# DLRM tower: five one-hot tables instead of seven, loads moved to the sync queue in pieces, a split pick accumulation, and one uniform loop over the batch tiles

A Trainium2 kernel in raw Bass, reviewed for correctness before it was run.

## The reference

~~~python
import numpy as np
import jax
import jax.numpy as jnp
def _softmax(x, axis=-1):
    return jax.nn.softmax(x, axis=axis)
def _gelu(x):
    return jax.nn.gelu(x, approximate=True)
def _silu(x):
    return jax.nn.silu(x)
def _sigmoid(x):
    return jax.nn.sigmoid(x)
def _layernorm(x, axis=-1, eps=1e-05):
    m = jnp.mean(x, axis=axis, keepdims=True)
    v = jnp.var(x, axis=axis, keepdims=True)
    return (x - m) / jnp.sqrt(v + eps)
def _scatter_add(tgt, idx, src, axis=0):
    return tgt.at[idx].add(src)
def _segment_sum(src, seg, n):
    return jax.ops.segment_sum(src, seg, n)
kernel_name = 'mk_dlrm_tower_d1_rec_r8_c0591b'
def setup_inputs(seed: int=0):
    np.random.seed(seed)
    _w = jnp.asarray
    def _rec_inputs():
        import jax
        import jax.numpy as jnp
        _tk = jax.random.key(seed)
        ids = jnp.stack([jax.random.randint(jax.random.fold_in(_tk, 200 + f), (512,), 0, v, jnp.int32) for f, v in enumerate([125000, 1000, 1000, 12500, 1000, 1000, 12500, 1250, 12500, 12500, 12500, 1000, 1250, 1000, 1000, 12500, 1000, 12500, 1250, 12500, 12500, 1250, 1000, 1000, 1000, 1000])], axis=1)
        tbl_0 = 0.05 * jax.random.normal(jax.random.fold_in(_tk, 500 + 0), (125000, 128), jnp.float32)
        tbl_1 = 0.05 * jax.random.normal(jax.random.fold_in(_tk, 500 + 1), (1000, 128), jnp.float32)
        tbl_2 = 0.05 * jax.random.normal(jax.random.fold_in(_tk, 500 + 2), (1000, 128), jnp.float32)
        tbl_3 = 0.05 * jax.random.normal(jax.random.fold_in(_tk, 500 + 3), (12500, 128), jnp.float32)
        tbl_4 = 0.05 * jax.random.normal(jax.random.fold_in(_tk, 500 + 4), (1000, 128), jnp.float32)
        tbl_5 = 0.05 * jax.random.normal(jax.random.fold_in(_tk, 500 + 5), (1000, 128), jnp.float32)
        tbl_6 = 0.05 * jax.random.normal(jax.random.fold_in(_tk, 500 + 6), (12500, 128), jnp.float32)
        tbl_7 = 0.05 * jax.random.normal(jax.random.fold_in(_tk, 500 + 7), (1250, 128), jnp.float32)
        tbl_8 = 0.05 * jax.random.normal(jax.random.fold_in(_tk, 500 + 8), (12500, 128), jnp.float32)
        tbl_9 = 0.05 * jax.random.normal(jax.random.fold_in(_tk, 500 + 9), (12500, 128), jnp.float32)
        tbl_10 = 0.05 * jax.random.normal(jax.random.fold_in(_tk, 500 + 10), (12500, 128), jnp.float32)
        tbl_11 = 0.05 * jax.random.normal(jax.random.fold_in(_tk, 500 + 11), (1000, 128), jnp.float32)
        tbl_12 = 0.05 * jax.random.normal(jax.random.fold_in(_tk, 500 + 12), (1250, 128), jnp.float32)
        tbl_13 = 0.05 * jax.random.normal(jax.random.fold_in(_tk, 500 + 13), (1000, 128), jnp.float32)
        tbl_14 = 0.05 * jax.random.normal(jax.random.fold_in(_tk, 500 + 14), (1000, 128), jnp.float32)
        tbl_15 = 0.05 * jax.random.normal(jax.random.fold_in(_tk, 500 + 15), (12500, 128), jnp.float32)
        tbl_16 = 0.05 * jax.random.normal(jax.random.fold_in(_tk, 500 + 16), (1000, 128), jnp.float32)
        tbl_17 = 0.05 * jax.random.normal(jax.random.fold_in(_tk, 500 + 17), (12500, 128), jnp.float32)
        tbl_18 = 0.05 * jax.random.normal(jax.random.fold_in(_tk, 500 + 18), (1250, 128), jnp.float32)
        tbl_19 = 0.05 * jax.random.normal(jax.random.fold_in(_tk, 500 + 19), (12500, 128), jnp.float32)
        tbl_20 = 0.05 * jax.random.normal(jax.random.fold_in(_tk, 500 + 20), (12500, 128), jnp.float32)
        tbl_21 = 0.05 * jax.random.normal(jax.random.fold_in(_tk, 500 + 21), (1250, 128), jnp.float32)
        tbl_22 = 0.05 * jax.random.normal(jax.random.fold_in(_tk, 500 + 22), (1000, 128), jnp.float32)
        tbl_23 = 0.05 * jax.random.normal(jax.random.fold_in(_tk, 500 + 23), (1000, 128), jnp.float32)
        tbl_24 = 0.05 * jax.random.normal(jax.random.fold_in(_tk, 500 + 24), (1000, 128), jnp.float32)
        tbl_25 = 0.05 * jax.random.normal(jax.random.fold_in(_tk, 500 + 25), (1000, 128), jnp.float32)
        _rk = jax.random.fold_in(_tk, 7)
        r_bottom_output = -0.000520686 + 1.00062 * jax.random.normal(jax.random.fold_in(_rk, 101), (512, 128), jnp.float32)
        W_top1 = 0.0456912 * jax.random.normal(jax.random.fold_in(_tk, 801), (479, 512), jnp.float32)
        W_top2 = 0.0441942 * jax.random.normal(jax.random.fold_in(_tk, 802), (512, 256), jnp.float32)
        W_top3 = 0.0625 * jax.random.normal(jax.random.fold_in(_tk, 803), (256, 1), jnp.float32)
        b_top1 = jnp.zeros((512,), jnp.float32)
        b_top2 = jnp.zeros((256,), jnp.float32)
        return (r_bottom_output, ids, tbl_0, tbl_1, tbl_2, tbl_3, tbl_4, tbl_5, tbl_6, tbl_7, tbl_8, tbl_9, tbl_10, tbl_11, tbl_12, tbl_13, tbl_14, tbl_15, tbl_16, tbl_17, tbl_18, tbl_19, tbl_20, tbl_21, tbl_22, tbl_23, tbl_24, tbl_25, W_top1, b_top1, W_top2, b_top2, W_top3)
    r_bottom_output, ids, tbl_0, tbl_1, tbl_2, tbl_3, tbl_4, tbl_5, tbl_6, tbl_7, tbl_8, tbl_9, tbl_10, tbl_11, tbl_12, tbl_13, tbl_14, tbl_15, tbl_16, tbl_17, tbl_18, tbl_19, tbl_20, tbl_21, tbl_22, tbl_23, tbl_24, tbl_25, W_top1, b_top1, W_top2, b_top2, W_top3 = _rec_inputs()
    def _L0_rec_setup():
        import jax, jax.numpy as jnp
        import numpy as np
        NUM_FEATURES = 27
        _TRIU_I, _TRIU_J = np.triu_indices(NUM_FEATURES, k=1)
        key = jax.random.key(seed)
        k1, k2 = jax.random.split(key)
        bottom_output = jax.random.normal(k1, (2048, 128), dtype=jnp.float32)
        embeddings = jax.random.normal(k2, (2048, 26, 128), dtype=jnp.float32)
        return {'bottom_output': bottom_output, 'embeddings': embeddings}
    _L0_rec_all = _L0_rec_setup()
    _L0_rec_in = {k: v for k, v in _L0_rec_all.items() if k in ()}
    del _L0_rec_all
    return {'r_bottom_output': r_bottom_output, 'ids': ids, 'tbl_0': tbl_0, 'tbl_1': tbl_1, 'tbl_2': tbl_2, 'tbl_3': tbl_3, 'tbl_4': tbl_4, 'tbl_5': tbl_5, 'tbl_6': tbl_6, 'tbl_7': tbl_7, 'tbl_8': tbl_8, 'tbl_9': tbl_9, 'tbl_10': tbl_10, 'tbl_11': tbl_11, 'tbl_12': tbl_12, 'tbl_13': tbl_13, 'tbl_14': tbl_14, 'tbl_15': tbl_15, 'tbl_16': tbl_16, 'tbl_17': tbl_17, 'tbl_18': tbl_18, 'tbl_19': tbl_19, 'tbl_20': tbl_20, 'tbl_21': tbl_21, 'tbl_22': tbl_22, 'tbl_23': tbl_23, 'tbl_24': tbl_24, 'tbl_25': tbl_25, 'W_top1': W_top1, 'b_top1': b_top1, 'W_top2': W_top2, 'b_top2': b_top2, 'W_top3': W_top3}
def reference(r_bottom_output, ids, tbl_0, tbl_1, tbl_2, tbl_3, tbl_4, tbl_5, tbl_6, tbl_7, tbl_8, tbl_9, tbl_10, tbl_11, tbl_12, tbl_13, tbl_14, tbl_15, tbl_16, tbl_17, tbl_18, tbl_19, tbl_20, tbl_21, tbl_22, tbl_23, tbl_24, tbl_25, W_top1, b_top1, W_top2, b_top2, W_top3):
    import jax
    import jax.numpy as jnp
    def _L0_rec_ref(bottom_output, embeddings):
        import jax, jax.numpy as jnp
        import numpy as np
        NUM_FEATURES = 27
        _TRIU_I, _TRIU_J = np.triu_indices(NUM_FEATURES, k=1)
        all_emb = jnp.concatenate([bottom_output[:, None, :], embeddings], axis=1)
        gram = jnp.einsum('bfd,bgd->bfg', all_emb, all_emb)
        return gram[:, _TRIU_I, _TRIU_J]
    e = jnp.stack([tbl_0[ids[:, 0]], tbl_1[ids[:, 1]], tbl_2[ids[:, 2]], tbl_3[ids[:, 3]], tbl_4[ids[:, 4]], tbl_5[ids[:, 5]], tbl_6[ids[:, 6]], tbl_7[ids[:, 7]], tbl_8[ids[:, 8]], tbl_9[ids[:, 9]], tbl_10[ids[:, 10]], tbl_11[ids[:, 11]], tbl_12[ids[:, 12]], tbl_13[ids[:, 13]], tbl_14[ids[:, 14]], tbl_15[ids[:, 15]], tbl_16[ids[:, 16]], tbl_17[ids[:, 17]], tbl_18[ids[:, 18]], tbl_19[ids[:, 19]], tbl_20[ids[:, 20]], tbl_21[ids[:, 21]], tbl_22[ids[:, 22]], tbl_23[ids[:, 23]], tbl_24[ids[:, 24]], tbl_25[ids[:, 25]]], axis=1)
    z = _L0_rec_ref(r_bottom_output, e)
    z = z.reshape(z.shape[0], -1)
    h = jnp.concatenate([z, r_bottom_output], axis=1)
    h = jnp.maximum(h @ W_top1 + b_top1, 0.0)
    h = jnp.maximum(h @ W_top2 + b_top2, 0.0)
    y = h @ W_top3
    return y
_drawn_inputs = setup_inputs
def setup_inputs(seed=0):
    import zlib
    import numpy as np
    out = dict(_drawn_inputs(seed))
    spreads = {'b_top1': (0.0, 0.1), 'b_top2': (0.0, 0.1)}
    factors = {}
    for name, (base, spread) in spreads.items():
        noise = np.random.default_rng([zlib.crc32(name.encode()), seed]).standard_normal(out[name].shape)
        drawn = base * np.exp(spread * noise) if base else spread * noise
        out[name] = jnp.asarray(drawn.astype(out[name].dtype))
    for name, factor in factors.items():
        out[name] = (out[name] * factor).astype(out[name].dtype)
    return out
~~~

## The kernel before

This version passed the check below.

~~~python
import concourse.bass as bass
from concourse import mybir
from contextlib import ExitStack
BATCH, DIM, TABLES = 512, 128, 26
FEATURES = TABLES + 1
SLOTS = 32
TILE = 128
TILES = BATCH // TILE
HID1, HID2 = 512, 256
TURN = 4
COLS = FEATURES - 1
STRIPS = 4
CHUNKS = -(-COLS // STRIPS)
SPG = 4
BGROUPS = 8
BATCHES = TILE // SPG // BGROUPS
PICKED = [1, 2, 4, 5, 11, 13, 14]
PICKS = len(PICKED)
GATHERED = [f for f in range(TABLES) if f not in PICKED]
ORDER = PICKED + GATHERED
PICK_ROWS = 1000
RPP = -(-PICK_ROWS // 128)
FIRST_G = 1 + PICKS
LATE = STRIPS * (CHUNKS - 1)
TURNS = [list(range(i, min(i + TURN, LATE + 1))) for i in range(FIRST_G, LATE + 1, TURN)]
TURNS.append(list(range(LATE + 1, FEATURES)))
LCOLS = FEATURES - 1 - LATE
NT = len(TURNS)
EVEN, ODD = (NT + 1) // 2, NT // 2
LAST_ROWS = 96
OPENING_PE, OPENING_DVE, OPENING_ACT = [], [], []
for _i in range(max(PICKS, NT + 2)):
    if _i < PICKS:
        OPENING_PE.append(("pick", _i))
        OPENING_DVE.append(("pick", _i))
        OPENING_ACT.append(("high", _i))
    if _i == 0:
        OPENING_DVE.append(("bottom", 0))
    if 1 <= _i <= NT:
        OPENING_PE.append(("turn", _i - 1))
    if 1 <= _i <= PICKS:
        OPENING_ACT.append(("out", _i - 1))
    if 2 <= _i <= NT + 1:
        (OPENING_ACT if _i % 2 else OPENING_DVE).append(("turn", _i - 2))
if PICKS == max(PICKS, NT + 2):
    OPENING_ACT.append(("out", PICKS - 1))
def strip_columns(j, last_chunk):
    return sum(1 for q in range(CHUNKS if last_chunk else CHUNKS - 1) if 1 + STRIPS * q + j <= COLS)
def dlrm_tower(nc, bottom, ids, picked_ids, picked, tables, w1, w2, b2, w3, out):
    f32, f32r, i32 = mybir.dt.float32, mybir.dt.float32r, mybir.dt.int32
    ALU, ACT = mybir.AluOpType, mybir.ActivationFunctionType
    with ExitStack() as ctx:
        def sb(name, shape, dt=f32):
            return ctx.enter_context(nc.sbuf_tensor(name, shape, dt))
        def ps(name, shape):
            return ctx.enter_context(nc.psum_tensor(name, shape, f32))
        def sem(name):
            return ctx.enter_context(nc.semaphore(name))
        ids_all = sb("ids_all", [128, TILES, TABLES], i32)
        ids_wide = sb("ids_wide", [128, PICKS, BATCH], i32)
        row_int = sb("row_int", [128, RPP], i32)
        row_of = sb("row_of", [128, RPP])
        table_raw = [sb(f"table_raw{i}", [128, RPP, DIM]) for i in range(2)]
        table_hi = [sb(f"table_hi{i}", [128, RPP, DIM], f32r) for i in range(2)]
        table_lo = [sb(f"table_lo{i}", [128, RPP, DIM], f32r) for i in range(2)]
        onehot = [sb(f"onehot{i}", [128, RPP, BATCH], f32r) for i in range(2)]
        picks = sb("picks", [128, PICKS, BATCH])
        bottom_rows = sb("bottom_rows", [128, TILES, DIM])
        bottom_t = sb("bottom_t", [128, BATCH])
        rows = sb("rows", [128, FEATURES - FIRST_G, DIM])
        features = sb("features", [128, TILE, SLOTS])
        pairs = sb("pairs", [128, CHUNKS, TILE])
        ident = sb("ident", [128, 128])
        w1_sb = sb("w1_sb", [128, CHUNKS + 1, HID1])
        w2_sb = sb("w2_sb", [128, HID1 // 128, HID2])
        b2_sb = sb("b2_sb", [128, HID2 // 128])
        w3_sb = sb("w3_sb", [128, HID2 // 128])
        h1 = sb("h1", [128, HID1 // 128, TILE])
        h2 = sb("h2", [128, HID2 // 128, TILE])
        y_sb = sb("y_sb", [1, BATCH])
        turn_ps = [ps(f"turn_ps{i}", [128, TURN, TILE]) for i in range(2)]
        prod_ps = [ps(f"prod_ps{i}", [128, BGROUPS, 128]) for i in range(2)]
        h1_ps = ps("h1_ps", [128, HID1 // 128, TILE])
        h2_ps = ps("h2_ps", [128, 4, TILE])
        pick_ps = [h1_ps, h2_ps]
        late_ps = prod_ps[0][:, 0:TILE * LCOLS // 128, :].rearrange("p a (m c) -> p (a m) c", c=SPG * LCOLS)
        ids_in = sem("ids_in")
        wide_in = sem("wide_in")
        table_in = [sem(f"table_in{i}") for i in range(2)]
        bottom_in = sem("bottom_in")
        w1_in = sem("w1_in")
        mlp_in = sem("mlp_in")
        rows_in = [sem(f"rows_in{g}") for g in range(NT)]
        ident_zero = sem("ident_zero")
        ident_ready = sem("ident_ready")
        row_int_ready = sem("row_int_ready")
        row_of_ready = sem("row_of_ready")
        hi_ready = sem("hi_ready")
        lo_ready = sem("lo_ready")
        onehot_ready = sem("onehot_ready")
        picked_done = sem("picked_done")
        picks_ready = sem("picks_ready")
        pads_ready = sem("pads_ready")
        bottom_turned = sem("bottom_turned")
        bottom_ready = sem("bottom_ready")
        turned = sem("turned")
        feat_dve = sem("feat_dve")
        feat_act = sem("feat_act")
        static_put = sem("static_put")
        prods_done = sem("prods_done")
        pairs_dve = sem("pairs_dve")
        pairs_act = sem("pairs_act")
        h1_done = sem("h1_done")
        h1_ready = sem("h1_ready")
        h2_done = sem("h2_done")
        h2_ready = sem("h2_ready")
        y_done = sem("y_done")
        y_ready = sem("y_ready")
        out_done = sem("out_done")
        block = ctx.enter_context(nc.Block())
        @block.sync
        def _(sp):
            sp.dma_start(ids_all[:], ids).then_inc(ids_in, 16)
            sp.dma_start(table_raw[0][:], picked[0]).then_inc(table_in[0], 16)
            sp.dma_start(table_raw[1][:], picked[1]).then_inc(table_in[1], 16)
            sp.dma_start(bottom_rows[:], bottom.rearrange("(t p) d -> p t d", p=TILE)).then_inc(bottom_in, 16)
            for i in range(2, PICKS):
                sp.wait_ge(lo_ready, i - 1)
                sp.wait_ge(hi_ready, i - 1)
                sp.dma_start(table_raw[i % 2][:], picked[i]).then_inc(table_in[i % 2], 16)
            sp.wait_ge(y_ready, TILES)
            sp.dma_start(out.rearrange("b n -> n b"), y_sb[:]).then_inc(out_done, 16)
            sp.wait_ge(out_done, 16)
        @block.gpsimd
        def _(pool):
            nc.gpsimd.iota(row_int[:], pattern=[[1, RPP]], base=0, channel_multiplier=RPP).then_inc(row_int_ready, 1)
            nc.gpsimd.memset(ident[:], 0.0).then_inc(ident_zero, 1)
            pool.wait_ge(ident_zero, 1)
            nc.gpsimd.affine_select(out=ident[:], in_=ident[:], compare_op=ALU.not_equal, fill=1.0, base=0,
                                    pattern=[[-1, 128]], channel_multiplier=1).then_inc(ident_ready, 1)
            pool.wait_ge(ids_in, 16)
            for t in range(TILES):
                for g, turn in enumerate(TURNS):
                    if t >= 1:
                        pool.wait_ge(turned, NT * (t - 1) + g + 1)
                    for slot in turn:
                        table = ORDER[slot - 1]
                        nc.gpsimd.indirect_dma_start(
                            out=rows[:, slot - FIRST_G, :], out_offset=None, in_=tables[table],
                            in_offset=bass.IndirectOffsetOnAxis(ap=ids_all[:, t, table:table + 1], axis=0),
                        ).then_inc(rows_in[g], 16)
        def copy_features(engine_copy, g):
            turn = TURNS[g]
            dst = features[:, :, turn[0]:turn[-1] + 1].rearrange("p b f -> p f b")
            return engine_copy(dst, turn_ps[g % 2][:, 0:len(turn), :])
        def copy_pairs(engine_copy, k, strips, last_chunk=True):
            view = pairs[:].rearrange("p q (k m s) -> p k s m q", k=BATCHES, s=SPG)
            cols = COLS if last_chunk else LATE
            for s in strips:
                for j in range(STRIPS):
                    n = strip_columns(j, last_chunk)
                    c = s * cols + j
                    src = prod_ps[k % 2][32 * s:32 * s + 32, :, c:c + STRIPS * (n - 1) + 1:STRIPS]
                    last = engine_copy(view[32 * j:32 * j + 32, k, s, :, 0:n], src)
            return last
        def copy_late_pairs(engine_copy, strips):
            view = pairs[:, CHUNKS - 1, :].rearrange("p (m s) -> p s m", s=SPG)
            for s in strips:
                for j in range(LCOLS):
                    last = engine_copy(view[32 * j:32 * j + 32, s, :], late_ps[32 * s:32 * s + 32, :, s * LCOLS + j])
            return last
        @block.vector
        def _(dve):
            def pick_operands(i):
                dve.wait_ge(table_in[i % 2], 16 * (i // 2 + 1))
                dve.wait_ge(hi_ready, i + 1)
                if i >= 2:
                    dve.wait_ge(picked_done, i - 1)
                nc.vector.tensor_tensor(table_lo[i % 2][:], table_raw[i % 2][:], table_hi[i % 2][:].bitcast(f32),
                                        ALU.subtract).then_inc(lo_ready, 1)
                for c in range(RPP):
                    last = nc.vector.tensor_scalar(onehot[i % 2][:, c, :], ids_wide[:, i, :], row_of[:, c:c + 1],
                                                   None, ALU.is_equal)
                last.then_inc(onehot_ready, 1)
            def features_out(t, g):
                dve.wait_ge(turned, NT * t + g + 1)
                copy_features(nc.vector.tensor_copy, g).then_inc(feat_dve, 1)
            def static_features(t):
                nc.vector.tensor_copy(features[:, :, 0], bottom_t[:, bass.ts(t, TILE)])
                nc.vector.tensor_copy(features[:, :, 1:FIRST_G].rearrange("p b f -> p f b"),
                                      picks[:, :, bass.ts(t, TILE)]).then_inc(static_put, 1)
            def pairs_out(t, last_chunk=True):
                for k in range(BATCHES):
                    dve.wait_ge(prods_done, BATCHES * t + k + 1)
                    copy_pairs(nc.vector.tensor_copy, k, (0, 1), last_chunk).then_inc(pairs_dve, 1)
            nc.vector.memset(features[:, :, FEATURES:SLOTS], 0.0)
            nc.vector.memset(pairs[64:96, CHUNKS - 1, :], 1.0).then_inc(pads_ready, 1)
            dve.wait_ge(row_int_ready, 1)
            nc.vector.tensor_copy(row_of[:], row_int[:]).then_inc(row_of_ready, 1)
            dve.wait_ge(row_of_ready, 1)
            dve.wait_ge(wide_in, 16)
            for kind, n in OPENING_DVE:
                if kind == "pick":
                    pick_operands(n)
                elif kind == "turn":
                    features_out(0, n)
                else:
                    dve.wait_ge(bottom_turned, 1)
                    nc.vector.tensor_copy(bottom_t[:], turn_ps[1][:].rearrange("p t b -> p (t b)")
                                          ).then_inc(bottom_ready, 1)
            dve.wait_ge(bottom_ready, 1)
            dve.wait_ge(picks_ready, PICKS)
            static_features(0)
            pairs_out(0)
            with dve.Fori(1, TILES - 1) as t:
                static_features(t)
                for g in range(0, NT, 2):
                    features_out(t, g)
                pairs_out(t)
            t = TILES - 1
            static_features(t)
            for g in range(0, NT - 1, 2):
                features_out(t, g)
            pairs_out(t, False)
            if (NT - 1) % 2 == 0:
                features_out(t, NT - 1)
            dve.wait_ge(prods_done, BATCHES * TILES + 1)
            copy_late_pairs(nc.vector.tensor_copy, (0, 1)).then_inc(pairs_dve, 1)
        @block.scalar
        def _(act):
            def table_high(i):
                act.wait_ge(table_in[i % 2], 16 * (i // 2 + 1))
                if i >= 2:
                    act.wait_ge(picked_done, i - 1)
                nc.scalar.copy(table_hi[i % 2][:], table_raw[i % 2][:]).then_inc(hi_ready, 1)
            def pick_out(i):
                act.wait_ge(picked_done, i + 1)
                nc.scalar.copy(picks[:, i, :], pick_ps[i % 2][:].rearrange("p a b -> p (a b)")
                               ).then_inc(picks_ready, 1)
            def features_out(t, g):
                act.wait_ge(turned, NT * t + g + 1)
                copy_features(nc.scalar.copy, g).then_inc(feat_act, 1)
            def pairs_out(t, last_chunk=True):
                for k in range(BATCHES):
                    act.wait_ge(prods_done, BATCHES * t + k + 1)
                    copy_pairs(nc.scalar.copy, k, (2, 3), last_chunk).then_inc(pairs_act, 1)
            def h1_out(t):
                act.wait_ge(h1_done, t + 1)
                nc.scalar.activation(h1[:], h1_ps[:], ACT.Relu).then_inc(h1_ready, 1)
            def h2_out(t):
                act.wait_ge(h2_done, t + 1)
                for m in range(HID2 // 128):
                    last = nc.scalar.activation(h2[:, m, :], h2_ps[:, m, :], ACT.Relu, bias=b2_sb[:, m:m + 1])
                last.then_inc(h2_ready, 1)
            def y_out(t):
                act.wait_ge(y_done, t + 1)
                nc.scalar.copy(y_sb[0:1, bass.ts(t, TILE)], h2_ps[0:1, 2, :]).then_inc(y_ready, 1)
            act.dma_start(ids_wide[:], picked_ids.partition_broadcast(128)).then_inc(wide_in, 16)
            act.dma_start(w1_sb[:], w1.rearrange("(c p) n -> p c n", p=128)).then_inc(w1_in, 16)
            act.dma_start(w2_sb[:], w2.rearrange("(c p) n -> p c n", p=128)).then_inc(mlp_in, 16)
            act.dma_start(b2_sb[:], b2).then_inc(mlp_in, 16)
            act.dma_start(w3_sb[:], w3).then_inc(mlp_in, 16)
            for kind, n in OPENING_ACT:
                if kind == "high":
                    table_high(n)
                elif kind == "out":
                    pick_out(n)
                else:
                    features_out(0, n)
            pairs_out(0)
            act.wait_ge(mlp_in, 48)
            with act.Fori(1, TILES - 1) as t:
                h1_out(t - 1)
                features_out(t, 1)
                h2_out(t - 1)
                y_out(t - 1)
                for g in range(3, NT, 2):
                    features_out(t, g)
                pairs_out(t)
            t = TILES - 1
            h1_out(t - 1)
            features_out(t, 1)
            h2_out(t - 1)
            y_out(t - 1)
            for g in range(3, NT - 1, 2):
                features_out(t, g)
            pairs_out(t, False)
            if (NT - 1) % 2 == 1:
                features_out(t, NT - 1)
            act.wait_ge(prods_done, BATCHES * TILES + 1)
            copy_late_pairs(nc.scalar.copy, (2, 3)).then_inc(pairs_act, 1)
            h1_out(t)
            h2_out(t)
            y_out(t)
        @block.tensor
        def _(pe):
            def pick(i):
                pe.wait_ge(hi_ready, i + 1)
                pe.wait_ge(lo_ready, i + 1)
                pe.wait_ge(onehot_ready, i + 1)
                if i >= 2:
                    pe.wait_ge(picks_ready, i - 1)
                acc = pick_ps[i % 2][:].rearrange("p a b -> p (a b)")
                for c in range(RPP):
                    for part in (table_hi, table_lo):
                        last = nc.tensor.matmul(acc, part[i % 2][:, c, :], onehot[i % 2][:, c, :],
                                                start=(c == 0 and part is table_hi),
                                                stop=(c == RPP - 1 and part is table_lo))
                last.then_inc(picked_done, 1)
            def turn(t, g):
                pe.wait_ge(rows_in[g], 16 * len(TURNS[g]) * (t + 1))
                if g >= 2:
                    if g % 2 == 0:
                        pe.wait_ge(feat_dve, EVEN * t + g // 2)
                    else:
                        pe.wait_ge(feat_act, ODD * t + g // 2)
                for i, slot in enumerate(TURNS[g]):
                    last = nc.tensor.transpose(turn_ps[g % 2][:, i, :], rows[:, slot - FIRST_G, :], ident[:])
                last.then_inc(turned, 1)
            def product(out_ps, b, first_col, end_col):
                return nc.tensor.matmul(out_ps, features[:, b:b + SPG, :].rearrange("p b f -> p (b f)"),
                                        features[:, b:b + SPG, first_col:end_col], start=True, stop=True)
            def products(t, first, late):
                pe.wait_ge(static_put, t + 1)
                for k in range(BATCHES):
                    if not (first and k < 2):
                        pe.wait_ge(pairs_dve, BATCHES * t + k - 1)
                        pe.wait_ge(pairs_act, BATCHES * t + k - 1)
                    cols = LATE if late else COLS
                    for m in range(BGROUPS):
                        last = product(prod_ps[k % 2][:, m, 0:SPG * cols], (k * BGROUPS + m) * SPG, 1, 1 + cols)
                    last.then_inc(prods_done, 1)
            def layer1(t, chunks):
                for n in range(HID1 // 128):
                    for c in chunks:
                        k = LAST_ROWS if c == CHUNKS - 1 else 128
                        rhs = bottom_t[:, bass.ts(t, TILE)] if c == CHUNKS else pairs[0:k, c, :]
                        last = nc.tensor.matmul(h1_ps[:, n, :], w1_sb[0:k, c, 128 * n:128 * n + 128], rhs,
                                                start=(c == CHUNKS and n == 0), stop=(c == CHUNKS - 1),
                                                skip_group_check=True)
                return last
            ALL_CHUNKS = [CHUNKS] + list(range(CHUNKS))
            def layer1_whole(t):
                pe.wait_ge(pairs_dve, BATCHES * (t + 1))
                pe.wait_ge(pairs_act, BATCHES * (t + 1))
                layer1(t, ALL_CHUNKS).then_inc(h1_done, 1)
            def layer2(t):
                pe.wait_ge(h1_ready, t + 1)
                for m in range(HID2 // 128):
                    for c in range(HID1 // 128):
                        last = nc.tensor.matmul(h2_ps[:, m, :], w2_sb[:, c, 128 * m:128 * m + 128], h1[:, c, :],
                                                start=(c == 0), stop=(c == HID1 // 128 - 1))
                last.then_inc(h2_done, 1)
            def layer3(t):
                pe.wait_ge(h2_ready, t + 1)
                for m in range(HID2 // 128):
                    last = nc.tensor.matmul(h2_ps[0:1, 2, :], w3_sb[:, m:m + 1], h2[:, m, :],
                                            start=(m == 0), stop=(m == HID2 // 128 - 1))
                last.then_inc(y_done, 1)
            def turns_over_mlp(t, turns):
                for g in turns:
                    turn(t, g)
                    if g < 3:
                        (layer1_whole, layer2, layer3)[g](t - 1)
            pe.wait_ge(ident_ready, 1)
            pe.wait_ge(bottom_in, 16)
            for t in range(TILES):
                last = nc.tensor.transpose(turn_ps[1][:, t, :], bottom_rows[:, t, :], ident[:])
            last.then_inc(bottom_turned, 1)
            for kind, n in OPENING_PE:
                if kind == "pick":
                    pick(n)
                else:
                    if n == 1:
                        pe.wait_ge(bottom_ready, 1)
                    turn(0, n)
            pe.wait_ge(pads_ready, 1)
            pe.wait_ge(feat_dve, EVEN)
            pe.wait_ge(feat_act, ODD)
            products(0, True, False)
            pe.wait_ge(w1_in, 16)
            pe.wait_ge(mlp_in, 48)
            with pe.Fori(1, TILES - 1) as t:
                turns_over_mlp(t, range(NT))
                pe.wait_ge(feat_dve, EVEN * (t + 1))
                pe.wait_ge(feat_act, ODD * (t + 1))
                products(t, False, False)
                pe.wait_ge(y_ready, t)
            t = TILES - 1
            turns_over_mlp(t, range(NT - 1))
            pe.wait_ge(feat_dve, EVEN * t + (NT - 1 + 1) // 2)
            pe.wait_ge(feat_act, ODD * t + (NT - 1) // 2)
            products(t, False, True)
            pe.wait_ge(pairs_dve, BATCHES * TILES)
            pe.wait_ge(pairs_act, BATCHES * TILES)
            pe.wait_ge(y_ready, t)
            layer1(t, ALL_CHUNKS[:-1])
            turn(t, NT - 1)
            pe.wait_ge(feat_dve, EVEN * TILES)
            pe.wait_ge(feat_act, ODD * TILES)
            for m in range(TILE // SPG):
                last = product(late_ps[:, m, :], m * SPG, 1 + LATE, FEATURES)
            last.then_inc(prods_done, 1)
            pe.wait_ge(pairs_dve, BATCHES * TILES + 1)
            pe.wait_ge(pairs_act, BATCHES * TILES + 1)
            layer1(t, ALL_CHUNKS[-1:]).then_inc(h1_done, 1)
            layer2(t)
            layer3(t)
_GATHERED = [f"tbl_{f}" for f in GATHERED]
def kernel(**inputs):
    import numpy as _np
    import concourse.bacc as _bacc
    from concourse import mybir as _mybir
    from concourse.bass_utils import run_bass_kernel_spmd as _run
    arrays = {n: _np.ascontiguousarray(inputs[n]) for n in ["r_bottom_output", "W_top2"] + _GATHERED}
    for n in ("b_top2", "W_top3"):
        arrays[n] = _np.ascontiguousarray(_np.asarray(inputs[n]).reshape(HID2 // 128, 128).T)
    ids = _np.asarray(inputs["ids"])
    arrays["picked_ids"] = _np.ascontiguousarray(ids[:, PICKED].T)
    picked = _np.zeros((PICKS, 128 * RPP, DIM), _np.float32)
    for i, f in enumerate(PICKED):
        picked[i, :PICK_ROWS] = _np.asarray(inputs[f"tbl_{f}"])
    arrays["picked"] = picked.reshape(PICKS, 128, RPP, DIM)
    arrays["ids"] = _np.ascontiguousarray(ids.reshape(TILES, TILE, TABLES).transpose(1, 0, 2))
    w = _np.asarray(inputs["W_top1"])
    w1 = _np.zeros(((CHUNKS + 1) * 128, HID1), w.dtype)
    pair_row = _np.zeros((FEATURES, FEATURES), _np.int64)
    first, second = _np.triu_indices(FEATURES, k=1)
    pair_row[first, second] = pair_row[second, first] = _np.arange(len(first))
    feature = _np.array([0] + [1 + f for f in ORDER])
    w1[128 * ((second - 1) // STRIPS) + 32 * ((second - 1) % STRIPS) + first] = \
        w[pair_row[feature[first], feature[second]]]
    w1[128 * (CHUNKS - 1) + 64] = _np.asarray(inputs["b_top1"])
    w1[128 * CHUNKS:] = w[len(first):]
    arrays["W_top1"] = w1
    nc = _bacc.Bacc("TRN2", target_bir_lowering=False, num_devices=1)
    ap = {n: nc.dram_tensor(f"in_{n}_dram", a.shape, _mybir.dt.from_np(a.dtype), kind="ExternalInput").ap()
          for n, a in arrays.items()}
    out = nc.dram_tensor("out_0_dram", (BATCH, 1), _mybir.dt.float32, kind="ExternalOutput").ap()
    dlrm_tower(nc, ap["r_bottom_output"], ap["ids"], ap["picked_ids"].rearrange("a b -> (a b)"), ap["picked"],
               {f: ap[f"tbl_{f}"] for f in GATHERED}, ap["W_top1"], ap["W_top2"],
               ap["b_top2"], ap["W_top3"], out)
    r = _run(nc, [{f"in_{n}_dram": a for n, a in arrays.items()}], core_ids=[0])
    return r.results[0]["out_0_dram"]
~~~

## The change

Five small tables instead of seven are looked up by one-hot matmul, and the other 21 are gathered. All loads except the gathers now go out from the sync queue: the picked ids one table at a time, then table data, then the weights in chunks. The one-hots are built before the table arrives, so the high-part matmuls can start chunk by chunk and the low-part matmuls follow. The special last tile with its late columns is removed, so tiles 1 to 3 share one loop in which the previous tile's MLP layers are spread between the transpose turns.

~~~diff
--- before.py
+++ after.py
@@ -13,19 +13,16 @@
 CHUNKS = -(-COLS // STRIPS)
 SPG = 4
 BGROUPS = 8
 BATCHES = TILE // SPG // BGROUPS
-PICKED = [1, 2, 4, 5, 11, 13, 14]
+PICKED = [1, 2, 4, 5, 11]
 PICKS = len(PICKED)
 GATHERED = [f for f in range(TABLES) if f not in PICKED]
 ORDER = PICKED + GATHERED
 PICK_ROWS = 1000
 RPP = -(-PICK_ROWS // 128)
 FIRST_G = 1 + PICKS
-LATE = STRIPS * (CHUNKS - 1)
-TURNS = [list(range(i, min(i + TURN, LATE + 1))) for i in range(FIRST_G, LATE + 1, TURN)]
-TURNS.append(list(range(LATE + 1, FEATURES)))
-LCOLS = FEATURES - 1 - LATE
+TURNS = [list(range(i, min(i + TURN, FEATURES))) for i in range(FIRST_G, FEATURES, TURN)]
 NT = len(TURNS)
 EVEN, ODD = (NT + 1) // 2, NT // 2
 LAST_ROWS = 96
 OPENING_PE, OPENING_DVE, OPENING_ACT = [], [], []
@@ -43,10 +40,10 @@
     if 2 <= _i <= NT + 1:
         (OPENING_ACT if _i % 2 else OPENING_DVE).append(("turn", _i - 2))
 if PICKS == max(PICKS, NT + 2):
     OPENING_ACT.append(("out", PICKS - 1))
-def strip_columns(j, last_chunk):
-    return sum(1 for q in range(CHUNKS if last_chunk else CHUNKS - 1) if 1 + STRIPS * q + j <= COLS)
+def strip_columns(j):
+    return sum(1 for q in range(CHUNKS) if 1 + STRIPS * q + j <= COLS)
 def dlrm_tower(nc, bottom, ids, picked_ids, picked, tables, w1, w2, b2, w3, out):
     f32, f32r, i32 = mybir.dt.float32, mybir.dt.float32r, mybir.dt.int32
     ALU, ACT = mybir.AluOpType, mybir.ActivationFunctionType
     with ExitStack() as ctx:
@@ -82,11 +79,10 @@
         prod_ps = [ps(f"prod_ps{i}", [128, BGROUPS, 128]) for i in range(2)]
         h1_ps = ps("h1_ps", [128, HID1 // 128, TILE])
         h2_ps = ps("h2_ps", [128, 4, TILE])
         pick_ps = [h1_ps, h2_ps]
-        late_ps = prod_ps[0][:, 0:TILE * LCOLS // 128, :].rearrange("p a (m c) -> p (a m) c", c=SPG * LCOLS)
         ids_in = sem("ids_in")
-        wide_in = sem("wide_in")
+        wide_in = [sem(f"wide_in{i}") for i in range(PICKS)]
         table_in = [sem(f"table_in{i}") for i in range(2)]
         bottom_in = sem("bottom_in")
         w1_in = sem("w1_in")
         mlp_in = sem("mlp_in")
@@ -120,15 +116,21 @@
         block = ctx.enter_context(nc.Block())
         @block.sync
         def _(sp):
             sp.dma_start(ids_all[:], ids).then_inc(ids_in, 16)
-            sp.dma_start(table_raw[0][:], picked[0]).then_inc(table_in[0], 16)
-            sp.dma_start(table_raw[1][:], picked[1]).then_inc(table_in[1], 16)
-            sp.dma_start(bottom_rows[:], bottom.rearrange("(t p) d -> p t d", p=TILE)).then_inc(bottom_in, 16)
-            for i in range(2, PICKS):
-                sp.wait_ge(lo_ready, i - 1)
-                sp.wait_ge(hi_ready, i - 1)
+            for i in range(PICKS):
+                sp.dma_start(ids_wide[:, i, :], picked_ids[i].partition_broadcast(128)).then_inc(wide_in[i], 16)
+                if i >= 2:
+                    sp.wait_ge(lo_ready, i - 1)
+                    sp.wait_ge(hi_ready, i - 1)
                 sp.dma_start(table_raw[i % 2][:], picked[i]).then_inc(table_in[i % 2], 16)
+                if i == 0:
+                    sp.dma_start(bottom_rows[:], bottom.rearrange("(t p) d -> p t d", p=TILE)).then_inc(bottom_in, 16)
+            for c in range(CHUNKS + 1):
+                sp.dma_start(w1_sb[:, c, :], w1[128 * c:128 * c + 128, :]).then_inc(w1_in, 16)
+            sp.dma_start(w2_sb[:], w2.rearrange("(c p) n -> p c n", p=128)).then_inc(mlp_in, 16)
+            sp.dma_start(b2_sb[:], b2).then_inc(mlp_in, 16)
+            sp.dma_start(w3_sb[:], w3).then_inc(mlp_in, 16)
             sp.wait_ge(y_ready, TILES)
             sp.dma_start(out.rearrange("b n -> n b"), y_sb[:]).then_inc(out_done, 16)
             sp.wait_ge(out_done, 16)
         @block.gpsimd
@@ -152,54 +154,46 @@
         def copy_features(engine_copy, g):
             turn = TURNS[g]
             dst = features[:, :, turn[0]:turn[-1] + 1].rearrange("p b f -> p f b")
             return engine_copy(dst, turn_ps[g % 2][:, 0:len(turn), :])
-        def copy_pairs(engine_copy, k, strips, last_chunk=True):
+        def copy_pairs(engine_copy, k, strips):
             view = pairs[:].rearrange("p q (k m s) -> p k s m q", k=BATCHES, s=SPG)
-            cols = COLS if last_chunk else LATE
             for s in strips:
                 for j in range(STRIPS):
-                    n = strip_columns(j, last_chunk)
-                    c = s * cols + j
+                    n = strip_columns(j)
+                    c = s * COLS + j
                     src = prod_ps[k % 2][32 * s:32 * s + 32, :, c:c + STRIPS * (n - 1) + 1:STRIPS]
                     last = engine_copy(view[32 * j:32 * j + 32, k, s, :, 0:n], src)
-            return last
-        def copy_late_pairs(engine_copy, strips):
-            view = pairs[:, CHUNKS - 1, :].rearrange("p (m s) -> p s m", s=SPG)
-            for s in strips:
-                for j in range(LCOLS):
-                    last = engine_copy(view[32 * j:32 * j + 32, s, :], late_ps[32 * s:32 * s + 32, :, s * LCOLS + j])
             return last
         @block.vector
         def _(dve):
             def pick_operands(i):
+                dve.wait_ge(wide_in[i], 16)
+                if i >= 2:
+                    dve.wait_ge(picked_done, i - 1)
+                for c in range(RPP):
+                    nc.vector.tensor_scalar(onehot[i % 2][:, c, :], ids_wide[:, i, :], row_of[:, c:c + 1],
+                                            None, ALU.is_equal).then_inc(onehot_ready, 1)
                 dve.wait_ge(table_in[i % 2], 16 * (i // 2 + 1))
                 dve.wait_ge(hi_ready, i + 1)
-                if i >= 2:
-                    dve.wait_ge(picked_done, i - 1)
                 nc.vector.tensor_tensor(table_lo[i % 2][:], table_raw[i % 2][:], table_hi[i % 2][:].bitcast(f32),
                                         ALU.subtract).then_inc(lo_ready, 1)
-                for c in range(RPP):
-                    last = nc.vector.tensor_scalar(onehot[i % 2][:, c, :], ids_wide[:, i, :], row_of[:, c:c + 1],
-                                                   None, ALU.is_equal)
-                last.then_inc(onehot_ready, 1)
             def features_out(t, g):
                 dve.wait_ge(turned, NT * t + g + 1)
                 copy_features(nc.vector.tensor_copy, g).then_inc(feat_dve, 1)
             def static_features(t):
                 nc.vector.tensor_copy(features[:, :, 0], bottom_t[:, bass.ts(t, TILE)])
                 nc.vector.tensor_copy(features[:, :, 1:FIRST_G].rearrange("p b f -> p f b"),
                                       picks[:, :, bass.ts(t, TILE)]).then_inc(static_put, 1)
-            def pairs_out(t, last_chunk=True):
+            def pairs_out(t):
                 for k in range(BATCHES):
                     dve.wait_ge(prods_done, BATCHES * t + k + 1)
-                    copy_pairs(nc.vector.tensor_copy, k, (0, 1), last_chunk).then_inc(pairs_dve, 1)
+                    copy_pairs(nc.vector.tensor_copy, k, (0, 1)).then_inc(pairs_dve, 1)
             nc.vector.memset(features[:, :, FEATURES:SLOTS], 0.0)
             nc.vector.memset(pairs[64:96, CHUNKS - 1, :], 1.0).then_inc(pads_ready, 1)
             dve.wait_ge(row_int_ready, 1)
             nc.vector.tensor_copy(row_of[:], row_int[:]).then_inc(row_of_ready, 1)
             dve.wait_ge(row_of_ready, 1)
-            dve.wait_ge(wide_in, 16)
             for kind, n in OPENING_DVE:
                 if kind == "pick":
                     pick_operands(n)
                 elif kind == "turn":
@@ -211,22 +205,13 @@
             dve.wait_ge(bottom_ready, 1)
             dve.wait_ge(picks_ready, PICKS)
             static_features(0)
             pairs_out(0)
-            with dve.Fori(1, TILES - 1) as t:
+            with dve.Fori(1, TILES) as t:
                 static_features(t)
                 for g in range(0, NT, 2):
                     features_out(t, g)
                 pairs_out(t)
-            t = TILES - 1
-            static_features(t)
-            for g in range(0, NT - 1, 2):
-                features_out(t, g)
-            pairs_out(t, False)
-            if (NT - 1) % 2 == 0:
-                features_out(t, NT - 1)
-            dve.wait_ge(prods_done, BATCHES * TILES + 1)
-            copy_late_pairs(nc.vector.tensor_copy, (0, 1)).then_inc(pairs_dve, 1)
         @block.scalar
         def _(act):
             def table_high(i):
                 act.wait_ge(table_in[i % 2], 16 * (i // 2 + 1))
@@ -239,12 +224,12 @@
                                ).then_inc(picks_ready, 1)
             def features_out(t, g):
                 act.wait_ge(turned, NT * t + g + 1)
                 copy_features(nc.scalar.copy, g).then_inc(feat_act, 1)
-            def pairs_out(t, last_chunk=True):
+            def pairs_out(t):
                 for k in range(BATCHES):
                     act.wait_ge(prods_done, BATCHES * t + k + 1)
-                    copy_pairs(nc.scalar.copy, k, (2, 3), last_chunk).then_inc(pairs_act, 1)
+                    copy_pairs(nc.scalar.copy, k, (2, 3)).then_inc(pairs_act, 1)
             def h1_out(t):
                 act.wait_ge(h1_done, t + 1)
                 nc.scalar.activation(h1[:], h1_ps[:], ACT.Relu).then_inc(h1_ready, 1)
             def h2_out(t):
@@ -254,13 +239,8 @@
                 last.then_inc(h2_ready, 1)
             def y_out(t):
                 act.wait_ge(y_done, t + 1)
                 nc.scalar.copy(y_sb[0:1, bass.ts(t, TILE)], h2_ps[0:1, 2, :]).then_inc(y_ready, 1)
-            act.dma_start(ids_wide[:], picked_ids.partition_broadcast(128)).then_inc(wide_in, 16)
-            act.dma_start(w1_sb[:], w1.rearrange("(c p) n -> p c n", p=128)).then_inc(w1_in, 16)
-            act.dma_start(w2_sb[:], w2.rearrange("(c p) n -> p c n", p=128)).then_inc(mlp_in, 16)
-            act.dma_start(b2_sb[:], b2).then_inc(mlp_in, 16)
-            act.dma_start(w3_sb[:], w3).then_inc(mlp_in, 16)
             for kind, n in OPENING_ACT:
                 if kind == "high":
                     table_high(n)
                 elif kind == "out":
@@ -268,45 +248,34 @@
                 else:
                     features_out(0, n)
             pairs_out(0)
             act.wait_ge(mlp_in, 48)
-            with act.Fori(1, TILES - 1) as t:
+            with act.Fori(1, TILES) as t:
+                features_out(t, 1)
                 h1_out(t - 1)
-                features_out(t, 1)
+                features_out(t, 3)
                 h2_out(t - 1)
+                if NT > 5:
+                    features_out(t, 5)
                 y_out(t - 1)
-                for g in range(3, NT, 2):
-                    features_out(t, g)
                 pairs_out(t)
-            t = TILES - 1
-            h1_out(t - 1)
-            features_out(t, 1)
-            h2_out(t - 1)
-            y_out(t - 1)
-            for g in range(3, NT - 1, 2):
-                features_out(t, g)
-            pairs_out(t, False)
-            if (NT - 1) % 2 == 1:
-                features_out(t, NT - 1)
-            act.wait_ge(prods_done, BATCHES * TILES + 1)
-            copy_late_pairs(nc.scalar.copy, (2, 3)).then_inc(pairs_act, 1)
-            h1_out(t)
-            h2_out(t)
-            y_out(t)
+            h1_out(TILES - 1)
+            h2_out(TILES - 1)
+            y_out(TILES - 1)
         @block.tensor
         def _(pe):
             def pick(i):
                 pe.wait_ge(hi_ready, i + 1)
-                pe.wait_ge(lo_ready, i + 1)
-                pe.wait_ge(onehot_ready, i + 1)
                 if i >= 2:
                     pe.wait_ge(picks_ready, i - 1)
                 acc = pick_ps[i % 2][:].rearrange("p a b -> p (a b)")
                 for c in range(RPP):
-                    for part in (table_hi, table_lo):
-                        last = nc.tensor.matmul(acc, part[i % 2][:, c, :], onehot[i % 2][:, c, :],
-                                                start=(c == 0 and part is table_hi),
-                                                stop=(c == RPP - 1 and part is table_lo))
+                    pe.wait_ge(onehot_ready, RPP * i + c + 1)
+                    nc.tensor.matmul(acc, table_hi[i % 2][:, c, :], onehot[i % 2][:, c, :], start=(c == 0), stop=False)
+                pe.wait_ge(lo_ready, i + 1)
+                for c in range(RPP):
+                    last = nc.tensor.matmul(acc, table_lo[i % 2][:, c, :], onehot[i % 2][:, c, :],
+                                            start=False, stop=(c == RPP - 1))
                 last.then_inc(picked_done, 1)
             def turn(t, g):
                 pe.wait_ge(rows_in[g], 16 * len(TURNS[g]) * (t + 1))
                 if g >= 2:
@@ -316,35 +285,33 @@
                         pe.wait_ge(feat_act, ODD * t + g // 2)
                 for i, slot in enumerate(TURNS[g]):
                     last = nc.tensor.transpose(turn_ps[g % 2][:, i, :], rows[:, slot - FIRST_G, :], ident[:])
                 last.then_inc(turned, 1)
-            def product(out_ps, b, first_col, end_col):
-                return nc.tensor.matmul(out_ps, features[:, b:b + SPG, :].rearrange("p b f -> p (b f)"),
-                                        features[:, b:b + SPG, first_col:end_col], start=True, stop=True)
-            def products(t, first, late):
+            def products(t, first):
                 pe.wait_ge(static_put, t + 1)
+                pe.wait_ge(feat_dve, EVEN * (t + 1))
+                pe.wait_ge(feat_act, ODD * (t + 1))
                 for k in range(BATCHES):
                     if not (first and k < 2):
                         pe.wait_ge(pairs_dve, BATCHES * t + k - 1)
                         pe.wait_ge(pairs_act, BATCHES * t + k - 1)
-                    cols = LATE if late else COLS
                     for m in range(BGROUPS):
-                        last = product(prod_ps[k % 2][:, m, 0:SPG * cols], (k * BGROUPS + m) * SPG, 1, 1 + cols)
+                        b = (k * BGROUPS + m) * SPG
+                        last = nc.tensor.matmul(
+                            prod_ps[k % 2][:, m, 0:SPG * COLS],
+                            features[:, b:b + SPG, :].rearrange("p b f -> p (b f)"),
+                            features[:, b:b + SPG, 1:FEATURES], start=True, stop=True)
                     last.then_inc(prods_done, 1)
-            def layer1(t, chunks):
+            def layer1(t):
+                pe.wait_ge(pairs_dve, BATCHES * (t + 1))
+                pe.wait_ge(pairs_act, BATCHES * (t + 1))
                 for n in range(HID1 // 128):
-                    for c in chunks:
+                    for c in range(CHUNKS + 1):
                         k = LAST_ROWS if c == CHUNKS - 1 else 128
                         rhs = bottom_t[:, bass.ts(t, TILE)] if c == CHUNKS else pairs[0:k, c, :]
                         last = nc.tensor.matmul(h1_ps[:, n, :], w1_sb[0:k, c, 128 * n:128 * n + 128], rhs,
-                                                start=(c == CHUNKS and n == 0), stop=(c == CHUNKS - 1),
-                                                skip_group_check=True)
-                return last
-            ALL_CHUNKS = [CHUNKS] + list(range(CHUNKS))
-            def layer1_whole(t):
-                pe.wait_ge(pairs_dve, BATCHES * (t + 1))
-                pe.wait_ge(pairs_act, BATCHES * (t + 1))
-                layer1(t, ALL_CHUNKS).then_inc(h1_done, 1)
+                                                start=(c == 0), stop=(c == CHUNKS))
+                last.then_inc(h1_done, 1)
             def layer2(t):
                 pe.wait_ge(h1_ready, t + 1)
                 for m in range(HID2 // 128):
                     for c in range(HID1 // 128):
@@ -356,13 +323,8 @@
                 for m in range(HID2 // 128):
                     last = nc.tensor.matmul(h2_ps[0:1, 2, :], w3_sb[:, m:m + 1], h2[:, m, :],
                                             start=(m == 0), stop=(m == HID2 // 128 - 1))
                 last.then_inc(y_done, 1)
-            def turns_over_mlp(t, turns):
-                for g in turns:
-                    turn(t, g)
-                    if g < 3:
-                        (layer1_whole, layer2, layer3)[g](t - 1)
             pe.wait_ge(ident_ready, 1)
             pe.wait_ge(bottom_in, 16)
             for t in range(TILES):
                 last = nc.tensor.transpose(turn_ps[1][:, t, :], bottom_rows[:, t, :], ident[:])
@@ -374,39 +336,26 @@
                     if n == 1:
                         pe.wait_ge(bottom_ready, 1)
                     turn(0, n)
             pe.wait_ge(pads_ready, 1)
-            pe.wait_ge(feat_dve, EVEN)
-            pe.wait_ge(feat_act, ODD)
-            products(0, True, False)
-            pe.wait_ge(w1_in, 16)
+            products(0, True)
+            pe.wait_ge(w1_in, 16 * (CHUNKS + 1))
             pe.wait_ge(mlp_in, 48)
-            with pe.Fori(1, TILES - 1) as t:
-                turns_over_mlp(t, range(NT))
-                pe.wait_ge(feat_dve, EVEN * (t + 1))
-                pe.wait_ge(feat_act, ODD * (t + 1))
-                products(t, False, False)
+            with pe.Fori(1, TILES) as t:
+                turn(t, 0)
+                turn(t, 1)
+                layer1(t - 1)
+                turn(t, 2)
+                turn(t, 3)
+                layer2(t - 1)
+                for g in range(4, NT):
+                    turn(t, g)
+                layer3(t - 1)
+                products(t, False)
                 pe.wait_ge(y_ready, t)
-            t = TILES - 1
-            turns_over_mlp(t, range(NT - 1))
-            pe.wait_ge(feat_dve, EVEN * t + (NT - 1 + 1) // 2)
-            pe.wait_ge(feat_act, ODD * t + (NT - 1) // 2)
-            products(t, False, True)
-            pe.wait_ge(pairs_dve, BATCHES * TILES)
-            pe.wait_ge(pairs_act, BATCHES * TILES)
-            pe.wait_ge(y_ready, t)
-            layer1(t, ALL_CHUNKS[:-1])
-            turn(t, NT - 1)
-            pe.wait_ge(feat_dve, EVEN * TILES)
-            pe.wait_ge(feat_act, ODD * TILES)
-            for m in range(TILE // SPG):
-                last = product(late_ps[:, m, :], m * SPG, 1 + LATE, FEATURES)
-            last.then_inc(prods_done, 1)
-            pe.wait_ge(pairs_dve, BATCHES * TILES + 1)
-            pe.wait_ge(pairs_act, BATCHES * TILES + 1)
-            layer1(t, ALL_CHUNKS[-1:]).then_inc(h1_done, 1)
-            layer2(t)
-            layer3(t)
+            layer1(TILES - 1)
+            layer2(TILES - 1)
+            layer3(TILES - 1)
 _GATHERED = [f"tbl_{f}" for f in GATHERED]
 def kernel(**inputs):
     import numpy as _np
     import concourse.bacc as _bacc
@@ -436,9 +385,9 @@
     nc = _bacc.Bacc("TRN2", target_bir_lowering=False, num_devices=1)
     ap = {n: nc.dram_tensor(f"in_{n}_dram", a.shape, _mybir.dt.from_np(a.dtype), kind="ExternalInput").ap()
           for n, a in arrays.items()}
     out = nc.dram_tensor("out_0_dram", (BATCH, 1), _mybir.dt.float32, kind="ExternalOutput").ap()
-    dlrm_tower(nc, ap["r_bottom_output"], ap["ids"], ap["picked_ids"].rearrange("a b -> (a b)"), ap["picked"],
+    dlrm_tower(nc, ap["r_bottom_output"], ap["ids"], ap["picked_ids"], ap["picked"],
                {f: ap[f"tbl_{f}"] for f in GATHERED}, ap["W_top1"], ap["W_top2"],
                ap["b_top2"], ap["W_top3"], out)
     r = _run(nc, [{f"in_{n}_dram": a for n, a in arrays.items()}], core_ids=[0])
     return r.results[0]["out_0_dram"]
~~~

## The check

The check is the build for the chip, then a run in the instruction-level simulator with its race detector on. The run must end, and the outputs must be finite and agree with the reference within bounds. The ways it can end:

A. it passes
B. a data race: two accesses to the same memory (SBUF, PSUM or DRAM) that nothing orders, a PSUM bank conflict among them
C. a semaphore race: a wait that different increments can meet, or an increment or clear that is not ordered with a wait and can change what the wait sees
D. deadlock or hang: instructions wait on each other for ever, whether the build finds the cycle, the simulator stops, or the run times out
E. NaN or inf turns up in an output or on the way
F. wrong values: finite, but they differ from the reference by more than the check allows
G. a read of memory that was never written or still holds another tile's data, or an access out of bounds
H. the build refuses the kernel: no space, an operand or instruction that the hardware rules do not allow, or a check of the builder such as low-precision accumulation
I. the chip stops the program with an error

## The review, before the run

Constants: `PICKS`=5, `FIRST_G`=6, and `TURNS` is 6–9, 10–13, 14–17, 18–21, 22–25, 26. So `NT`=6 and `EVEN`=`ODD`=3. All five picked tables have 1000 rows.

**Pick pipeline.** This is the riskiest part.
- The vector engine adds 8 to `onehot_ready` per pick. PE waits `RPP * i + c + 1`, which is exactly the chunk it reads.
- `onehot[i % 2]` and `table_lo[i % 2]` are rewritten only after `dve.wait_ge(picked_done, i - 1)`, so pick i-2 is over.
- `table_hi` is guarded the same way on ACT. The vector engine's read of it is covered because PE waits `lo_ready` before `picked_done`.
- `table_raw` is reloaded after `lo_ready` and `hi_ready` reach i-1. Each `table_in` semaphore therefore has one load in flight.
- The accumulator starts at c==0 of the high part and stops at the last low part. No other PE write enters that bank in between. PE waits `picks_ready` before the first matmul.

**Opening order.**
- PE: bottom, p0, p1, t0, p2, t1, p3, t2, p4, t3, t4, t5.
- DVE: p0, bottom, p1, p2, t0, p3, p4, t2, t4.
- ACT: h0, h1, o0, h2, o1, h3, o2, t1, h4, o3, o4, t3, t5.
- Walking the waits finds no cycle. The bottom transposes precede the first pick, and t3 needs ACT's t1, which precedes h4.

**DMA semaphores.** The Trainium skill (DMA: Bandwidth & Descriptors) warns that several DMAs on one semaphore prove nothing before the full count.
- `w1_in` gets 8×16 and is waited at `16 * (CHUNKS + 1)` = 128. `mlp_in` is waited at 48. Both are totals.
- Each `wide_in[i]` has a single DMA.
- `rows_in[g]` is waited at the whole tile's count, and the pool regathers only after `turned`.

**Loop, t=1..3.**
- `turn(t,0)` and `turn(t,1)` have no feature wait. `products(t-1)` already waited for `EVEN * t` and `ODD * t`, so both `turn_ps` buffers are read out.
- Turns 2 to 5 wait for counts 3t+1, 3t+1, 3t+2 and 3t+2, which match the copies two turns back.
- ACT runs f1, h1, f3, h2, f5, y. PE runs t0, t1, L1, t2, t3, L2, t4, t5, L3. `turn(t,5)` needs ACT's f3, which follows `h1_out`, and L1 comes before it. No cycle.
- `features` is overwritten only after each copying engine has waited for all four `prods_done` of the previous tile.
- `pairs` is overwritten after `prods_done` of tile t, and PE issues those products after `layer1(t-1)`.
- `prod_ps` reuse waits 4t+k-1, so the copy two batches back is finished.
- `h1_ps`, h1 and h2 are ordered by the layer chain. `pe.wait_ge(y_ready, t)` protects `h2_ps`.
- The first `layer1` reuses the pick banks after `static_put`, which follows `picks_ready` = 5.
- The epilogue handles tile 3 on PE and ACT. `y_ready` reaches 4.

**PSUM flags.** `layer1` now uses `start=(c == 0), stop=(c == CHUNKS)`. Four groups share the bank but run one after another. A start clears written-bits and not data (the Trainium skill, PSUM — Partial Sum Buffer), so finished groups survive. `layer2` already works this way. The eight banks are just filled. DVE and ACT read `prod_ps` in different quadrants.

**Shapes and values.** `strip_columns` gives 7, 7, 6, 6. Rows 64–95 of the last chunk keep the 1.0 memset, row 64 meets `b_top1`, and `LAST_ROWS`=96 avoids the unwritten rows. The largest product column read is 101 of 104. `picked_ids[i].partition_broadcast(128)` gives [128, 512], matching its slice. `W_top1` is permuted by the new `ORDER`. SBUF use is about 140 KiB per partition. High/low numerics change only in summation order.

Least trusted: the split pick, with its per-chunk waits inside one accumulation. The counts close.

A 92%, B 2%, C 1%, D 1%, E 0.5%, F 1.5%, G 0.5%, H 1.3%, I 0.2%
Forecast: A

## The result

The version passed the check.

## Why

**Split pick.** `pick_operands` now attaches `.then_inc(onehot_ready, 1)` to each of its eight `tensor_scalar` instructions. PE waits `pe.wait_ge(onehot_ready, RPP * i + c + 1)`, so pick i reads chunk c only after that chunk is written. The five picks give 40 increments, and the last wait asks for 40.

The low half is ordered by `pe.wait_ge(lo_ready, i + 1)`. Reuse of `onehot` and `table_lo` is held back by `dve.wait_ge(picked_done, i - 1)`, which now stands before the first one-hot write.

Had the single increment per pick stayed, PE would have stopped in pick 0 at its wait for 3: DVE's picks 0 and 1 bring the count to 2, and its pick 2 waits `picked_done` for 1. Had the wait stayed at `i + 1`, nothing would have kept PE from reading chunks not yet written. Neither was run.

The accumulator starts at `start=(c == 0)` in the high loop and ends in the low loop, with no other write to that bank between. The one-hot leaves at most one nonzero row per column, so moving the low parts to the end only moves additions of zero.

**Loop order of ACT and PE.** In the new PE order, `layer3(t - 1)` stands after `turn(t, 5)`, and that turn waits `feat_act` for `ODD * t + 2`. ACT supplies the second of these copies with `features_out(t, 3)`, which stands before `y_out(t - 1)`.

The old ACT body had `y_out(t - 1)` before the copy of turn 3. With that order kept, ACT would stop in `y_out` for `y_done`. PE would stop earlier than `layer3`, in `turn(t, 5)`, for a copy that stands after `y_out` on ACT. Each would wait for the other; not run. The two bodies were moved together, so the cycle does not arise.

**Sync queue.** The `bottom_rows` load is issued at i == 0, before any wait on `lo_ready`. PE waits `bottom_in` before its first pick, and DVE's bottom step stands between its picks 0 and 1.

Placed after the loop, the load would sit behind SP's wait for `lo_ready` at 2. DVE could not reach that count before `bottom_turned`, and PE would be waiting for `bottom_in`. That is a cycle; not run. The weight loads do come after those waits, but nothing that feeds the picks needs them.

**DMA counts.** Each `wide_in[i]` carries one load. `w1_in` carries eight and is waited at `16 * (CHUNKS + 1)`, which is 128. `mlp_in` is waited at 48 of 48. No wait uses a partial count of several loads in flight.

**Reuse inside the loop.** `turn(t, 0)` and `turn(t, 1)` have no feature wait of their own. `products(t - 1)` ended that hazard with its waits for `feat_dve` at `EVEN * t` and `feat_act` at `ODD * t`. Moving these waits into `products` kept them for tile 0 too.

**`layer1` flags.** `start=(c == 0), stop=(c == CHUNKS)` opens four groups in one bank, each finished before the next starts, because n is the outer loop. A start clears written-bits and keeps data. With the loops swapped, later starts would have made earlier sums be overwritten; not run.

**Not settled.** There is one passing run, with no part left out. It does not show which of these waits is needed, how near the error bound the output came, or whether the new order is faster.

## On a chip

No chip run is shown. The pass leaves open how float32r products of the high and low table parts round on silicon. DVE and ACT read `prod_ps` in different 32-partition quadrants, which the Trainium skill (PSUM — Partial Sum Buffer) reports as running clean, so that part rests on a measured rule.

## The review in hindsight

The forecast was right. The deciding step was to match each semaphore's new total against its waits: eight `onehot_ready` increments per pick against `RPP * i + c + 1`, 128 on `w1_in`, and the feature counts at turns 2 to 5. The opening orders it lists for the three engines agree with the lists that the code builds.

One number is wrong. The review says "The largest product column read is 101 of 104". That is strip 3 with j=3. For j=1 the strip has n=7, so c is 79 and the last column is 79 + 24 = 103. Column 103 is the last one the matmul writes, so the conclusion stands but there is no slack.

The loop's cycle argument names only `turn(t,5)`. ACT's f3 has only f1 and h1 before it in the body, so `y_out(t - 1)`, which comes later, cannot hold that turn. The waits of `layer2`, `layer3` and `products` on ACT are left to the two listed orders.

## What to carry to other kernels

When a producer's increment moves from once per group to once per piece, recount every wait on that semaphore over all groups. When one engine's loop body is reordered, check each in-order partner for a wait that now stands before the instruction the other engine needs; both bodies may have to move together. When loads are split, wait for the full total, or give each load its own semaphore. For strided slices whose counts differ, compute the last index for every start, not only for the last start.
